# A change to a kernel

A Trainium2 kernel in raw Bass. Each change is traced through the code before it is run; then its result is given, and at the end why.

## The inputs

The reference program's inputs, by name, type and shape:

~~~text
x: float32 [128, 64, 128]
ctx_1024: float32 [128, 64, 128]
mask_1xS2_if1: int32 [1, 64]
L0_xattn_ln1_g: float32 [128]
L0_xattn_ln1_b: float32 [128]
L0_xattn_w_qkv: float32 [384, 128]
L0_xattn_w_prj1: float32 [128, 128]
L0_xattn_b_prj1: float32 [128]
L0_xattn_ln2_g: float32 [128]
L0_xattn_ln2_b: float32 [128]
L0_xattn_w_q: float32 [128, 128]
L0_xattn_w_kv: float32 [256, 128]
L0_xattn_w_prj2: float32 [128, 128]
L0_xattn_b_prj2: float32 [128]
L0_xattn_ln3_g: float32 [128]
L0_xattn_ln3_b: float32 [128]
L0_xattn_w_fc1: float32 [512, 128]
L0_xattn_b_fc1: float32 [512]
L0_xattn_w_fc2: float32 [128, 512]
L0_xattn_b_fc2: float32 [128]
L1_xattn_norm_w: float32 [128]
L1_xattn_Wq: float32 [128, 128]
L1_xattn_Wkv: float32 [256, 128]
L1_xattn_Wo: float32 [128, 128]
L2_xattn_Wqkv: float32 [128, 384]
L2_xattn_Wo1: float32 [128, 128]
L2_xattn_bo1: float32 [128]
L2_xattn_g1: float32 [128]
L2_xattn_b1: float32 [128]
L2_xattn_Wq: float32 [128, 128]
L2_xattn_Wk: float32 [128, 128]
L2_xattn_Wv: float32 [128, 128]
L2_xattn_Wo2: float32 [128, 128]
L2_xattn_bo2: float32 [128]
L2_xattn_g2: float32 [128]
L2_xattn_b2: float32 [128]
L2_xattn_W1: float32 [128, 512]
L2_xattn_bf1: float32 [512]
L2_xattn_W2: float32 [512, 128]
L2_xattn_bf2: float32 [128]
L2_xattn_g3: float32 [128]
L2_xattn_b3: float32 [128]
L3_xattn_Wqkv: float32 [128, 384]
L3_xattn_bqkv: float32 [384]
L3_xattn_Wos: float32 [128, 128]
L3_xattn_bos: float32 [128]
L3_xattn_Wq: float32 [128, 128]
L3_xattn_bq: float32 [128]
L3_xattn_Wkv: float32 [128, 256]
L3_xattn_bkv: float32 [256]
L3_xattn_Woc: float32 [128, 128]
L3_xattn_boc: float32 [128]
L3_xattn_W1: float32 [128, 512]
L3_xattn_b1: float32 [512]
L3_xattn_W2: float32 [512, 128]
L3_xattn_b2: float32 [128]
~~~

## The kernel

This version passes the check below. Parts that the changes do not touch are left out, as marked.

~~~python
from contextlib import ExitStack
import numpy as np
import concourse.bass as bass
from concourse import mybir
F32 = mybir.dt.float32
BF16 = mybir.dt.bfloat16
I32 = mybir.dt.int32
ALU = mybir.AluOpType
ACT = mybir.ActivationFunctionType
AX_X = mybir.AxisListType.X
P = 128
SEQS, LEN, DIM = 128, 64, 128
HEADS, HD = 16, 8
HID = 512
PAIRS = SEQS * LEN // P
STREAMS = 16
ROUNDS = PAIRS // STREAMS
LAYERS = 7
PER_ROUND = LAYERS * STREAMS
UNITS = PER_ROUND * ROUNDS
QUADS, SLOTS = 4, 4
HALVES = 2
HCH = HID // P
RING = 4
LAG = 1
QKV, TURN_IN, STATS = 2, 3, 4
VALUES, TURN_OUT, OUT = 2, 3, 4
MLP_TURN, UP, DOWN = 5, 6, 7
FIRST = 24
SCALE = float(HD) ** -0.5
MASKED = -1e30
MLP_H_STEP = 5
L0_SELF, L0_CROSS, L1_CROSS, L2_SELF, L2_CROSS, L3_SELF, L3_CROSS = range(LAYERS)
CROSS = {L0_CROSS, L1_CROSS, L2_CROSS, L3_CROSS}
PRE_NORM = {L0_SELF: 1e-5, L0_CROSS: 1e-5, L1_CROSS: 1e-6, L3_SELF: 1e-6, L3_CROSS: 1e-6}
POST_NORM = {L2_SELF: (0, 1e-5), L2_CROSS: (1, 1e-5)}
MLP = {L0_CROSS: 0, L2_CROSS: 1, L3_CROSS: 2}
MLP_PRE_NORM = {L0_CROSS: 1e-5, L3_CROSS: 1e-6}
MLP_POST_NORM = {L2_CROSS: (2, 1e-6)}
GELU = {L0_CROSS: ACT.Gelu, L2_CROSS: ACT.Gelu, L3_CROSS: ACT.Gelu_apprx_tanh}
MASK = {L0_SELF: 0, L2_SELF: 1, L2_CROSS: 2}
QK_BIAS = {L0_SELF: 12, L0_CROSS: 14, L3_SELF: 16, L3_CROSS: 18}
N_BIAS = 20
KV_ROW, KV_HOME = 2 * SLOTS * P, SLOTS - 1
Q_COLS, K_COLS, V_COLS = slice(0, P), slice(P, 2 * P), slice(2 * P, 3 * P)
CTX_TURN, H_TURN, ATTN_TURN, MLP_TURNED = range(4)
def stream_of(j):
    return j % STREAMS
def behind(j):
    return LAG * STREAMS * (j % 2)
def layer_of(j):
    return (j - behind(j)) % PER_ROUND // STREAMS
def round_of(j):
    return (j - behind(j)) // PER_ROUND
def in_program(n):
    return behind(n) <= n < UNITS + behind(n)
def exists(r, j):
    return not isinstance(r, int) or in_program(PER_ROUND * r + j)
def has_mlp(r, j):
    return exists(r, j) and layer_of(j) in MLP
def turns_of(n):
    return [part for part, there in ((H_TURN, in_program(n + TURN_IN)), (ATTN_TURN, in_program(n - TURN_OUT)),
                                     (MLP_TURNED, in_program(n - MLP_TURN) and layer_of(n - MLP_TURN) in MLP))
            if there]
class Norm:
    def __init__(self, sb, name, eps, steps, root):
        self.stats = sb(f"{name}_stats", [P, RING, 6])
        self.mean_var = sb(f"{name}_mean_var", [P, RING, 2])
        self.mean_sq = sb(f"{name}_mean_sq", [P, RING])
        self.var_eps = sb(f"{name}_var_eps", [P, RING])
        self.rstd = sb(f"{name}_rstd", [P, RING])
        self.normed = sb(f"{name}_normed", [P, RING, DIM])
        self.eps, self.steps, self.root = eps, steps, root
class Signal:
    def __init__(self, sem, per_layer=1, ring=1):
        self.sem = sem
        self.per_layer = [per_layer.get(layer, 0) if isinstance(per_layer, dict) else per_layer
                          for layer in range(LAYERS)]
        self.ring = ring
        self.round = STREAMS // ring * sum(self.per_layer)
        self.table = {}
    def total(self, n):
        if n not in self.table:
            self.table[n] = sum(self.per_layer[layer_of(i)] for i in range(n % self.ring, n + 1, self.ring)
                                if in_program(i))
        return self.table[n]
    def at(self, r, j, m=None):
        short = 0 if m is None else m - self.per_layer[layer_of(j)]
        if isinstance(r, int):
            return self.total(PER_ROUND * r + j) + short
        return r * self.round + (self.total(j) + short)
class PhaseSignal:
    def __init__(self, sem, happens):
        self.sem, self.happens = sem, happens
        self.table = {}
    def total(self, n):
        if n not in self.table:
            self.table[n] = sum(self.happens(i) for i in range(-STATS, n + 1))
        return self.table[n]
    def at(self, r, j):
        if isinstance(r, int):
            return self.total(PER_ROUND * r + j)
        return r * PER_ROUND + self.total(j)
def build(nc, a, out):
    ctx = ExitStack()
    with ctx:
        def sb(name, shape, dt=F32):
            return ctx.enter_context(nc.sbuf_tensor(name, shape, dt))
        def sem(name):
            return ctx.enter_context(nc.semaphore(name))
        def signal(name, per_layer=1, ring=1):
            return Signal(sem(name), per_layer, ring)
        ident = sb("ident", [P, P])
        half_ident = sb("half_ident", [P, 2, LEN], BF16)
        half_mask = sb("half_mask", [P, 2, 3, LEN], BF16)
# ... lines 116 to 151 left out
        x = sb("x", [P, STREAMS, DIM])
        x_bias = sb("x_bias", [P, STREAMS, DIM])
        ctx_t = sb("ctx_t", [P, STREAMS, P])
        qkv_rows = sb("qkv_rows", [P, RING, 3, P])
        k_slots = sb("k_slots", [P, RING, SLOTS, P])
        v_ones = sb("v_ones", [P, RING, 2, 32, HEADS // 2])
        zeros = sb("zeros", [P, KV_ROW])
        kv_dram = nc.dram_tensor("kv_dram", (RING, (P + 1) * KV_ROW), F32).ap()
        row_max = sb("row_max", [P, HEADS])
        shifted = sb("shifted", [P, 2, HALVES, 512])
        probs = sb("probs", [P, HALVES, 4, P])
        pv_sb = sb("pv_sb", [P, HALVES, P])
        recip = sb("recip", [P, HEADS])
        attn = sb("attn", [P, 2, DIM])
# ... lines 166 to 169 left out
        rope_a = sb("rope_a", [P, 2, P])
        rope_b = sb("rope_b", [P, 2, P])
        def banks(name, n=1):
            return ctx.enter_context(nc.psum_tensor(name, [P, n, 512] if n > 1 else [P, 512], F32))
# ... lines 174 to 176 left out
        ps_wide = banks("ps_wide")
        ps_turn = banks("ps_turn")
# ... lines 179 to 182 left out
        setup_mem = sem("setup_mem")
# ... lines 184 to 186 left out
        def turns_there(n):
            return 1 if turns_of(n) else 0
# ... lines 189 to 199 left out
        turns_ready = PhaseSignal(sem("turns_ready"), turns_there)
# ... lines 201 to 204 left out
        recip_done = signal("recip_done")
        attn_ready = signal("attn_ready")
        residual_done = signal("residual_done")
        mlp_residual_done = signal("mlp_residual_done", with_mlp)
# ... lines 209 to 211 left out
        pre_steps = signal("pre_steps", {n: 2 if n == L1_CROSS else 1 for n in PRE_NORM})
        rope_steps = signal("rope_steps", {L1_CROSS: 4})
        rope_ready = signal("rope_ready", {L1_CROSS: 1})
        twice = {n: 32 if n == L1_CROSS else 16 for n in range(LAYERS)}
        kv_written = [signal(f"kv_written{c}", twice, RING) for c in range(RING)]
        k_landed = [signal(f"k_landed{c}", 16, RING) for c in range(RING)]
        v_landed = [signal(f"v_landed{c}", 32, RING) for c in range(RING)]
        zeroed = sem("zeroed")
        rows_cleared = sem("rows_cleared")
        probs_ready = signal("probs_ready", HALVES)
        pv_copied = signal("pv_copied")
        turned_copied = PhaseSignal(sem("turned_copied"), turns_there)
        gelu_ready = signal("gelu_ready", with_mlp)
        rows_ready = signal("rows_ready", {n: 1 for n in range(LAYERS) if n != L1_CROSS})
        rope_v_ready = signal("rope_v_ready", {L1_CROSS: 1})
        post_rstd = signal("post_rstd", {n: 5 for n in POST_NORM})
        mlp_rstd = signal("mlp_rstd", {n: 3 for n in MLP_PRE_NORM})
# ... lines 229 to 239 left out
        x_bias_ready = signal("x_bias_ready")
        mlp_x_bias_ready = signal("mlp_x_bias_ready", with_mlp)
        def k_windows(c):
            lead = KV_HOME * P
            rows = kv_dram[c, lead:lead + P * KV_ROW].rearrange("(m x) -> m x", x=SLOTS * KV_ROW)
            return rows[:, 0:SLOTS * (KV_ROW - P)].rearrange("m (s y) -> m s y", s=SLOTS)[:, :, 0:SLOTS * P]
        def kv_rows(c):
            return kv_dram[c, 0:P * KV_ROW].rearrange("(p n x) -> p n x", n=2 * SLOTS, x=P)
        x_dram = a["x"].rearrange("(r n two) t c -> r n (two t) c", two=2, n=STREAMS)
        ctx_dram = a["ctx_1024"].rearrange("(r n two) t c -> r n (two t) c", two=2, n=STREAMS)
        out_dram = out.rearrange("(r n two) t c -> r n (two t) c", two=2, n=STREAMS)
        def of_round(dram, r, s):
            if isinstance(r, int):
                return dram[r, s]
            return dram[bass.ds(r, 1), s, :, :].rearrange("r p c -> (r p) c")
        BODY = range(FIRST, FIRST + PER_ROUND)
        LAST = range(FIRST, PER_ROUND + LAG * STREAMS + DOWN + 2)
        def rounds(eng, phase):
            for j in range(-STATS, FIRST):
                phase(0, j)
            with eng.Fori(0, ROUNDS - 1) as r:
                for j in BODY:
                    phase(r, j)
            for j in LAST:
                phase(ROUNDS - 1, j)
        def pre_source(j):
            return (x_in if layer_of(j) == L0_SELF else x)[:, stream_of(j), :]
        def turned_parts(r, j):
            if isinstance(r, int):
                return turns_of(PER_ROUND * r + j)
            return [H_TURN, ATTN_TURN] + ([MLP_TURNED] if layer_of(j - MLP_TURN) in MLP else [])
        def load_count(r, j):
            return r * 16 + 16 * (round_of(j) + 1)
        def first_round(r, j):
            return isinstance(r, int) and PER_ROUND * r + j < STREAMS + behind(j)
        def attention_x(layer):
            return post_x_ready if layer in POST_NORM else residual_done
        def last_x(layer):
            if layer in MLP:
                return mlp_post_x_ready if layer in MLP_POST_NORM else mlp_residual_done
            return attention_x(layer)
        def col(name, lo=0):
            return a[name][lo:lo + P].unsqueeze(1)
        def row(name):
            return a[name].unsqueeze(0).to_broadcast([P, DIM])
        def chunks(name, n):
            return a[name].rearrange("(n p) c -> p n c", p=P) if n > 1 else a[name]
# ... lines 287 to 299 left out
        N_FIRST = len(loads)
# ... lines 301 to 329 left out
        N_LOADS = len(loads)
        def load_constants(eng, which):
            for n in range(which, N_LOADS, 3):
                done = (first_in_pool if n < N_FIRST else consts_in_pool) if which == 2 else \
                       (first_in if n < N_FIRST else consts_in)
                eng.dma_start(*loads[n]).then_inc(done, 16)
        pool_first, pool_all = len(range(2, N_FIRST, 3)), len(range(2, N_LOADS, 3))
        def wait_first_loads(eng):
            eng.wait_ge(first_in, 16 * (N_FIRST - pool_first))
            eng.wait_ge(first_in_pool, 16 * pool_first)
        def wait_other_loads(eng):
            eng.wait_ge(consts_in, 16 * (N_LOADS - N_FIRST - (pool_all - pool_first)))
            eng.wait_ge(consts_in_pool, 16 * (pool_all - pool_first))
        def by_row(cols):
            return cols.rearrange("p (g d n) -> p g n d", n=SLOTS, d=HD)
        def by_head(cols):
            return cols.rearrange("p (g n d) -> p g n d", n=SLOTS, d=HD)
        def by_parity(cols):
            return cols.rearrange("p (e d h) -> p h e d", e=2, d=HD)
        def by_pair(cols):
            return cols.rearrange("p (h e d) -> p h e d", e=2, d=HD)
        scaled_to = [(by_row(w_q[:, 0, :]), 0), (by_row(w_k[:, 0, :]), 0), (by_parity(w_v[:, 0, :]), 0),
# ... lines 352 to 356 left out
        def setup_psum(n):
            bank = ps_scores[:, n // 4, :] if n < 4 * QUADS else ps_scores_t[:, :]
            return bank[:, (n % 4) * P:(n % 4 + 1) * P]
        N_MEM = 13
        STORED_0 = 1
        with nc.Block() as block:
            @block.sync
            def _(sp):
                load_constants(sp, 0)
                def spread(r, j):
                    c = j % RING
                    rows = kv_rows(c)
                    if layer_of(j) == L1_CROSS:
                        sp.wait_ge(rope_ready.sem, rope_ready.at(r, j))
                        sp.dma_start(rows[:, KV_HOME, :], qkv_rows[:, c, 1, :]).then_inc(kv_written[c].sem, 16)
                        sp.wait_ge(rope_v_ready.sem, rope_v_ready.at(r, j))
                        sp.dma_start(rows[:, KV_HOME + SLOTS, :], qkv_rows[:, c, 2, :]).then_inc(kv_written[c].sem, 16)
                    else:
                        sp.wait_ge(rows_ready.sem, rows_ready.at(r, j))
                        sp.dma_start(rows[:, KV_HOME::SLOTS, :], qkv_rows[:, c, 1:3, :]).then_inc(kv_written[c].sem, 16)
                    sp.wait_ge(kv_written[c].sem, kv_written[c].at(r, j))
                    sp.dma_start(k_slots[:, c, :, :], k_windows(c)).then_inc(k_landed[c].sem, 16)
                    v_home = rows[:, KV_HOME + SLOTS, :].rearrange("(b k) x -> k b x", b=2)
                    for e in range(2):
                        sp.dma_start(v_ones[64 * e:64 * e + 64, c, :, HD * e:HD * e + HD, :],
                                     v_home[:, :, 64 * e:64 * e + 64]).then_inc(v_landed[c].sem, 16)
                def load_next(r, j, n):
                    s = stream_of(j)
                    sp.wait_ge(x_bias_ready.sem, x_bias_ready.at(r, j))
                    sp.dma_start(x_in[:, s, :], of_round(x_dram, n, s)).then_inc(x_loaded[s], 16)
                    sp.wait_ge(turns_ready.sem, turns_ready.at(r, j - TURN_IN))
                    sp.dma_start(ctx_in[:, s, :], of_round(ctx_dram, n, s)).then_inc(ctx_loaded[s], 16)
                def store(r, j, n):
                    s = stream_of(j)
                    sp.wait_ge(mlp_residual_done.sem, mlp_residual_done.at(r, j))
                    sp.dma_start(of_round(out_dram, n, s), x[:, s, :]).then_inc(stored[s], 16)
                sp.wait_ge(zeroed, 1)
                for c in range(RING):
                    sp.dma_start(kv_rows(c).rearrange("p n x -> p (n x)"), zeros[:, :]).then_inc(rows_cleared, 16)
                for s in [*range(0, STREAMS, 2), *range(1, STREAMS, 2)]:
                    sp.dma_start(x_in[:, s, :], x_dram[0, s]).then_inc(x_loaded[s], 16)
                    sp.dma_start(ctx_in[:, s, :], ctx_dram[0, s]).then_inc(ctx_loaded[s], 16)
                sp.wait_ge(rows_cleared, 16 * RING)
                def phase(r, j, this, following):
                    if exists(r, j + QKV):
                        spread(r, j + QKV)
                    i = j - FIRST
                    if following is not None and i >= 0 and layer_of(i) == L0_SELF and in_program(i):
                        load_next(r, i, following)
                    i = j - DOWN - 1
                    if exists(r, i) and layer_of(i) == L3_CROSS:
                        store(r, i, this)
                for j in range(-STATS, FIRST):
                    phase(0, j, 0, None)
                with sp.Fori(0, ROUNDS - 1) as r:
                    this, following = sp.snap(r + 0), sp.snap(r + 1)
                    for j in BODY:
                        phase(r, j, this, following)
                for j in LAST:
                    phase(ROUNDS - 1, j, ROUNDS - 1, None)
                for s in range(STREAMS):
                    sp.wait_ge(stored[s], 16 * ROUNDS + STORED_0)
            @block.gpsimd
            def _(pool):
                load_constants(pool, 2)
                pool.memset(zeros[:, :], 0.0).then_inc(zeroed, 1)
                pool.memset(b_o_rows[:, L1_CROSS, :], 0.0).then_inc(setup_mem, 1)
                pool.memset(biases[:, N_BIAS - len(QK_BIAS) * 2:], 0.0).then_inc(setup_mem, 1)
                pool.memset(bias_wide[:, :], 0.0).then_inc(setup_mem, 1)
# ... lines 426 to 431 left out
                def inverse_root(r, j, norm):
                    b = j % RING
                    var = norm.mean_sq[:, b:b + 1] if layer_of(j) == L1_CROSS else norm.mean_var[:, b, 1:2]
                    pool.wait_ge(norm.steps.sem, norm.steps.at(r, j))
                    pool.tensor_tensor(norm.var_eps[:, b:b + 1], var, eps[norm.eps[layer_of(j)]][:, :],
                                       ALU.add).then_inc(norm.root.sem, 1)
                    pool.wait_ge(norm.root.sem, norm.root.at(r, j, 1))
                    pool.tensor_tensor(norm.rstd[:, b:b + 1], norm.var_eps[:, b:b + 1], minus_half[:, :],
                                       ALU.pow).then_inc(norm.root.sem, 1)
                def normalised(r, j, norm, src, rms=False):
                    b = j % RING
                    if not rms:
                        pool.tensor_tensor(norm.normed[:, b, :], src, norm.mean_var[:, b, 0:1]
                                           .to_broadcast([P, DIM]), ALU.subtract).then_inc(norm.root.sem, 1)
                        src = norm.normed[:, b, :]
                    pool.wait_ge(norm.root.sem, norm.root.at(r, j, 2 if rms else 3))
                    return pool.tensor_tensor(norm.normed[:, b, :], src, norm.rstd[:, b:b + 1]
                                              .to_broadcast([P, DIM]), ALU.mult)
                def pre_norm_end(r, j):
                    layer = layer_of(j)
                    if layer in PRE_NORM:
                        inverse_root(r, j, pre_norm)
                        normalised(r, j, pre_norm, pre_source(j), rms=layer == L1_CROSS) \
                            .then_inc(h_ready.sem, 1)
                def mlp_norm_end(r, j):
                    if layer_of(j) in MLP_PRE_NORM:
                        inverse_root(r, j, mlp_norm)
                        normalised(r, j, mlp_norm, x[:, stream_of(j), :]) \
                            .then_inc(mlp_h_ready.sem, MLP_H_STEP)
                def post_norm_end(r, j, norm, g, ready):
                    s, b = stream_of(j), j % RING
                    inverse_root(r, j, norm)
                    normalised(r, j, norm, x[:, s, :]).then_inc(norm.root.sem, 1)
                    pool.wait_ge(norm.root.sem, norm.root.at(r, j, 4))
                    pool.tensor_tensor(norm.normed[:, b, :], norm.normed[:, b, :], post_g[:, g, :],
                                       ALU.mult).then_inc(norm.root.sem, 1)
                    pool.wait_ge(norm.root.sem, norm.root.at(r, j, 5))
                    pool.tensor_tensor(x[:, s, :], norm.normed[:, b, :], post_b[:, g, :],
                                       ALU.add).then_inc(ready.sem, 1)
                def attention_bias(r, j):
                    layer, s = layer_of(j), stream_of(j)
                    if layer == L0_SELF:
                        pool.wait_ge(x_loaded[s], load_count(r, j))
                        src = x_in
                        if not first_round(r, j):
# ... lines 477 to 483 left out
                def mlp_bias(r, j):
                    layer, s = layer_of(j), stream_of(j)
                    pool.wait_ge(attention_x(layer).sem, attention_x(layer).at(r, j))
                    pool.tensor_tensor(x_bias[:, s, :], x[:, s, :], b_2_rows[:, MLP[layer], :],
                                       ALU.add).then_inc(mlp_x_bias_ready.sem, 1)
                def phase(r, j):
                    out, down = j - OUT, j - DOWN
                    if exists(r, j + 1):
                        attention_bias(r, j + 1)
                    if exists(r, down) and layer_of(down) in MLP_POST_NORM:
                        post_norm_end(r, down, mlp_post_norm, MLP_POST_NORM[layer_of(down)][0], mlp_post_x_ready)
                    if exists(r, out) and layer_of(out) in POST_NORM:
                        post_norm_end(r, out, post_norm, POST_NORM[layer_of(out)][0], post_x_ready)
                    if has_mlp(r, out):
                        mlp_norm_end(r, out)
                        mlp_bias(r, out)
                    if exists(r, j + STATS):
                        pre_norm_end(r, j + STATS)
                rounds(pool, phase)
            @block.scalar
            def _(act):
                load_constants(act, 1)
                wait_other_loads(act)
                act.wait_ge(setup_mem, N_MEM)
                act.wait_ge(setup_dve, SETUP_DVE)
                def copy_turned(r, j):
                    act.wait_ge(turns_ready.sem, turns_ready.at(r, j))
                    if exists(r, j + TURN_IN) and layer_of(j + TURN_IN) == L0_SELF:
                        nc.scalar.copy(ctx_t[:, stream_of(j + TURN_IN), :], ps_turn[:, 0:P]).then_inc(ctx_turned, 1)
                    parts = turned_parts(r, j)
                    lo, hi = parts[0], parts[-1] + 1
                    nc.scalar.copy(turned[:, lo:hi, :], ps_turn[:, lo * P:hi * P]
                                   .rearrange("p (n t) -> p n t", t=P)).then_inc(turned_copied.sem, 1)
                def copy_rows(r, j):
                    act.wait_ge(qkv_ready.sem, qkv_ready.at(r, j))
                    nc.scalar.copy(qkv_rows[:, j % RING, :, :], ps_wide[:, 0:3 * P]
                                   .rearrange("p (n t) -> p n t", t=P)).then_inc(rows_ready.sem, 1)
                def copy_rope_v(r, j):
                    act.wait_ge(qkv_ready.sem, qkv_ready.at(r, j))
                    nc.scalar.copy(qkv_rows[:, j % RING, 2, :], ps_turn[:, 0:P]).then_inc(rope_v_ready.sem, 1)
                def copy_pv(r, j):
                    act.wait_ge(pv_ready.sem, pv_ready.at(r, j))
                    nc.scalar.copy(pv_sb[:, :, :], ps_out[:, 0:256].rearrange("p (u t) -> p u t", u=2)) \
                        .then_inc(pv_copied.sem, 1)
                def gelus(r, j):
                    act.wait_ge(hidden_ready.sem, hidden_ready.at(r, j))
                    nc.scalar.activation(gelu[:, :, :], ps_wide[:, :].rearrange("p (c t) -> p c t", c=HCH),
                                         GELU[layer_of(j)]).then_inc(gelu_ready.sem, 1)
                def exps(r, j, u):
                    act.wait_ge(scores_t_ready.sem, scores_t_ready.at(r, j, u + 1))
                    nc.scalar.activation(probs[:, u, :, :], ps_scores_t[:, :]
                                         .rearrange("p (h t) -> p h t", h=4), ACT.Exp,
                                         scale=SCALE).then_inc(probs_ready.sem, 1)
                def phase(r, j):
                    if exists(r, j - VALUES):
                        copy_pv(r, j - VALUES)
                    if exists(r, j - 1):
                        exps(r, j - 1, 0)
                    if exists(r, j + QKV):
                        if layer_of(j + QKV) == L1_CROSS:
                            copy_rope_v(r, j + QKV)
                        else:
                            copy_rows(r, j + QKV)
                    if exists(r, j - 1):
                        exps(r, j - 1, 1)
                    if has_mlp(r, j - UP):
                        gelus(r, j - UP)
                    if turned_parts(r, j):
                        copy_turned(r, j)
                rounds(act, phase)
            @block.tensor
            def _(pe):
# ... lines 556 to 563 left out
                ins.then_inc(setup_pe, 1)
                pe.wait_ge(setup_dve, SETUP_WIDE)
                for i, layer in enumerate((0, 5, 6)):
                    nc.tensor.matmul(ps_turn[:, i * P:(i + 1) * P], b_v_wide[:, i, :], w_o[:, layer, :],
                                     start=True, stop=True)
                ins = nc.tensor.matmul(ps_turn[:, 384:388], order[:, :], natural_b[:, :], start=True, stop=True)
                ins.then_inc(setup_pe, 1)
                pe.wait_ge(setup_dve, SETUP_BIAS)
                nc.tensor.transpose(ps_out[:, 0:P], bias_wide[:, :], ident[:, :]).then_inc(setup_pe, 1)
                pe.wait_ge(setup_dve, SETUP_DVE)
                pe.wait_ge(setup_mem, N_MEM)
                def scores(r, j):
                    layer, c = layer_of(j), j % RING
                    if layer == L1_CROSS:
                        pe.wait_ge(rope_ready.sem, rope_ready.at(r, j))
                    pe.wait_ge(k_landed[c].sem, k_landed[c].at(r, j))
                    pe.wait_ge(shifted_ready.sem, shifted_ready.at(r, j - 1))
                    for g in range(QUADS):
                        rows = slice(32 * g, 32 * g + 32)
                        for b in range(2):
                            ins = nc.tensor.matmul(ps_scores[64 * b:64 * b + 64, g, 0:256],
                                                   qkv_rows[rows, c, 0, 64 * b:64 * b + 64],
                                                   k_slots[rows, c, :, 64 * b:64 * b + 64],
                                                   start=True, stop=layer not in MASK)
                    if layer in MASK:
                        for half in range(2):
                            for g in range(QUADS):
                                rows = slice(32 * g, 32 * g + 32)
                                for b in range(2):
                                    ins = nc.tensor.matmul(ps_scores[64 * b:64 * b + 64, g, 0:256],
                                                           half_ident[rows, half, :],
                                                           half_mask[rows, half, MASK[layer], :].unsqueeze(1)
                                                           .to_broadcast([32, SLOTS, LEN]),
                                                           start=False, stop=half == 1)
                    ins.then_inc(scores_ready.sem, 1)
                def values(r, j):
                    c = j % RING
                    pe.wait_ge(v_landed[c].sem, v_landed[c].at(r, j))
                    pe.wait_ge(attn_ready.sem, attn_ready.at(r, j - 1))
                    pe.wait_ge(probs_ready.sem, probs_ready.at(r, j))
                    for u in range(HALVES):
                        for b in range(2):
                            for h in range(4):
                                ins = nc.tensor.matmul(ps_out[32 * h:32 * h + 32,
                                                              u * P + 64 * b:u * P + 64 * b + 64],
                                                       v_ones[:, c, b, :, 4 * u + h],
                                                       probs[:, u, h, 64 * b:64 * b + 64], start=True, stop=True)
                    ins.then_inc(pv_ready.sem, 1)
                def transposes(r, j, u):
                    pe.wait_ge(shifted_ready.sem, shifted_ready.at(r, j, u + 1))
                    if u:
                        pe.wait_ge(probs_ready.sem, probs_ready.at(r, j, 1))
                    for h in range(4):
                        ins = nc.tensor.transpose(ps_scores_t[:, h * P:(h + 1) * P],
                                                  shifted[:, j % 2, u, h * P:(h + 1) * P], ident[:, :])
                    ins.then_inc(scores_t_ready.sem, 1)
                def turned_free(r, j):
                    pe.wait_ge(turned_copied.sem, turned_copied.at(r, j - 1))
                def wide_read(r, j):
                    if exists(r, j):
                        if layer_of(j) == L1_CROSS:
                            pe.wait_ge(rope_steps.sem, rope_steps.at(r, j))
                        else:
                            pe.wait_ge(rows_ready.sem, rows_ready.at(r, j))
                def qkv(r, j):
                    layer = layer_of(j)
# ... lines 630 to 649 left out
                def residuals_read(r, j):
                    pe.wait_ge(residual_done.sem, residual_done.at(r, j - OUT))
                    pe.wait_ge(mlp_residual_done.sem, mlp_residual_done.at(r, j - DOWN))
                def mlp_down(r, j):
                    pe.wait_ge(gelu_ready.sem, gelu_ready.at(r, j))
                    for c in range(HCH):
                        ins = nc.tensor.matmul(ps_turn[:, 256:384], gelu[:, c, :], w_2[:, MLP[layer_of(j)], c, :],
                                               start=c == 0, stop=c == HCH - 1)
                    ins.then_inc(mlp_y_ready.sem, 1)
                def project(r, j):
                    nc.tensor.matmul(ps_turn[:, P:2 * P], turned[:, ATTN_TURN, :], w_o[:, layer_of(j), :],
                                     start=True, stop=True).then_inc(y_ready.sem, 1)
                def pv_t(r, j):
                    pe.wait_ge(pv_copied.sem, pv_copied.at(r, j))
                    for u in range(HALVES):
                        ins = nc.tensor.transpose(ps_out[:, 256 + u * P:256 + (u + 1) * P], pv_sb[:, u, :],
                                                  ident[:, :])
                    ins.then_inc(pv_t_ready.sem, 1)
# ... lines 668 to 677 left out
                def turns(r, j):
# ... lines 679 to 681 left out
                    if has_mlp(r, j - MLP_TURN):
                        unit = j - MLP_TURN
                        layer = layer_of(unit)
                        if layer in MLP_PRE_NORM:
                            pe.wait_ge(mlp_h_ready.sem, mlp_h_ready.at(r, unit))
                            src = mlp_norm.normed[:, unit % RING, :]
                        else:
                            pe.wait_ge(attention_x(layer).sem, attention_x(layer).at(r, unit))
                            src = x[:, stream_of(unit), :]
                        ins = nc.tensor.transpose(ps_turn[:, 384:512], src, ident[:, :])
                    if exists(r, j + TURN_IN):
                        unit = j + TURN_IN
                        layer, s = layer_of(unit), stream_of(unit)
                        if layer in PRE_NORM:
                            pe.wait_ge(h_ready.sem, h_ready.at(r, unit))
                            src = pre_norm.normed[:, unit % RING, :]
                        else:
                            if layer_of(unit - STREAMS) in POST_NORM:
                                pe.wait_ge(post_x_ready.sem, post_x_ready.at(r, unit - STREAMS))
                            src = x[:, s, :]
                        if layer == L0_SELF:
                            pe.wait_ge(ctx_loaded[s], load_count(r, unit))
                            nc.tensor.transpose(ps_turn[:, 0:P], ctx_in[:, s, :], ident[:, :])
                        ins = nc.tensor.transpose(ps_turn[:, P:2 * P], src, ident[:, :])
                    if exists(r, j - TURN_OUT):
                        ins = nc.tensor.transpose(ps_turn[:, 256:384], attn[:, (j - TURN_OUT) % 2, :], ident[:, :])
                    ins.then_inc(turns_ready.sem, 1)
                def phase(r, j):
                    if exists(r, j):
                        scores(r, j)
                    if exists(r, j - VALUES):
                        values(r, j - VALUES)
                    if exists(r, j - 1):
                        transposes(r, j - 1, 0)
                    turned_free(r, j)
                    if not turned_parts(r, j - 1):
                        residuals_read(r, j - 1)
                    if has_mlp(r, j - DOWN):
                        mlp_down(r, j - DOWN)
                    if exists(r, j - OUT):
                        project(r, j - OUT)
                    if exists(r, j + QKV):
                        qkv(r, j + QKV)
                    if exists(r, j - VALUES):
                        pv_t(r, j - VALUES)
                    if exists(r, j - 1):
                        transposes(r, j - 1, 1)
                    if has_mlp(r, j - UP):
                        mlp_up(r, j - UP)
                    if turned_parts(r, j):
                        turns(r, j)
                rounds(pe, phase)
            @block.vector
            def _(dve):
                v = nc.vector
                for rows, one, zero in ((slice(0, 64), 16, 24), (slice(64, 128), 24, 16)):
                    v.memset(v_ones[rows, :, :, one:one + HD, :], 1.0).then_inc(setup_mem, 1)
                    v.memset(v_ones[rows, :, :, zero:zero + HD, :], 0.0).then_inc(setup_mem, 1)
                    v.memset(v_ones[rows, :, :, 24 - one:32 - one, :], 0.0).then_inc(setup_mem, 1)
                wait_first_loads(dve)
                for s in range(STREAMS):
                    v.memset(x[:, s, 0:1], 0.0).then_inc(stored[s], STORED_0)
                done = [0]
                def step(ins):
                    done[0] += 1
                    ins.then_inc(setup_dve, 1)
                def settle():
                    dve.wait_ge(setup_dve, done[0])
                dve.wait_ge(setup_pe, 1)
                def like(dst, src):
                    if len(dst.shape) == 2:
                        return src
                    return by_pair(src) if dst.shape[2] == 2 else by_head(src)
# ... lines 755 to 842 left out
                def mlp_norm_begin(r, j):
                    if layer_of(j) in MLP_PRE_NORM:
                        dve.wait_ge(residual_done.sem, residual_done.at(r, j))
                        dve.wait_ge(mlp_h_ready.sem, mlp_h_ready.at(r, j - RING))
                        norm_begin(r, j, mlp_norm, x[:, stream_of(j), :])
# ... lines 848 to 851 left out
                    def two(t):
                        return t.rearrange("p (b t) -> p b t", b=2)
# ... lines 854 to 857 left out
                                        ALU.mult).then_inc(rope_steps.sem, 1)
                def rope_sum(r, j):
                    dve.wait_ge(rope_steps.sem, rope_steps.at(r, j))
                    v.tensor_tensor(qkv_rows[:, j % RING, 0:2, :], rope_a[:, :, :], rope_b[:, :, :],
                                    ALU.add).then_inc(rope_ready.sem, 1)
                def maxima(r, j):
                    dve.wait_ge(scores_ready.sem, scores_ready.at(r, j))
                    v.tensor_reduce(row_max[:, :].rearrange("p (g n) -> p g n", n=SLOTS),
                                    ps_scores[:, :, 0:256].rearrange("p g (n k) -> p g n k", k=LEN),
                                    AX_X, ALU.max).then_inc(max_done.sem, 1)
                def shift(r, j, u):
                    dve.wait_ge(max_done.sem, max_done.at(r, j))
                    v.tensor_tensor(shifted[:, j % 2, u, :].rearrange("p (g n k) -> p g n k", n=SLOTS, k=LEN),
                                    ps_scores[:, 2 * u:2 * u + 2, 0:256].rearrange("p g (n k) -> p g n k", k=LEN),
                                    row_max[:, 8 * u:8 * u + 8].rearrange("p (g n) -> p g n", n=SLOTS).unsqueeze(3)
                                    .to_broadcast([P, 2, SLOTS, LEN]), ALU.subtract).then_inc(shifted_ready.sem, 1)
                def normalise(r, j):
                    dve.wait_ge(pv_t_ready.sem, pv_t_ready.at(r, j))
                    view = ps_out[:, 256:512].rearrange("p (h w e d) -> p h w e d", w=2, e=2, d=HD)
                    v.reciprocal(recip[:, :].rearrange("p (h e) -> p h e", e=2),
                                 view[:, :, 1, :, 0]).then_inc(recip_done.sem, 1)
                    dve.wait_ge(recip_done.sem, recip_done.at(r, j))
                    v.tensor_tensor(attn[:, j % 2, :].rearrange("p (h e d) -> p h e d", e=2, d=HD), view[:, :, 0, :, :],
                                    recip[:, :].rearrange("p (h e) -> p h e", e=2).unsqueeze(3)
                                    .to_broadcast([P, HEADS // 2, 2, HD]), ALU.mult).then_inc(attn_ready.sem, 1)
                def residual(r, j):
                    layer, s = layer_of(j), stream_of(j)
# ... lines 885 to 905 left out
                def phase(r, j):
                    rope = exists(r, j + QKV) and layer_of(j + QKV) == L1_CROSS
                    if exists(r, j):
                        maxima(r, j)
                        shift(r, j, 0)
                    if has_mlp(r, j - DOWN):
                        mlp_residual(r, j - DOWN)
                    if exists(r, j - OUT):
                        residual(r, j - OUT)
                    if rope:
                        rope_products(r, j + QKV)
                    if exists(r, j):
                        shift(r, j, 1)
                    if exists(r, j - VALUES):
                        normalise(r, j - VALUES)
                    if rope:
                        rope_sum(r, j + QKV)
                    if has_mlp(r, j - OUT):
                        mlp_norm_begin(r, j - OUT)
                    if exists(r, j + STATS):
                        pre_norm_begin(r, j + STATS)
                rounds(dve, phase)
SETUP_RAW_T = 8
SETUP_WIDE = SETUP_RAW_T + 9 + 11 + 4 + 3
SETUP_BIAS = SETUP_WIDE + 4 + 12 + 10 + 1 + 11 + 1 + 3
SETUP_DVE = SETUP_BIAS + 3 + 7
# ... lines 932 to 934 left out
    half = HD // 2
# ... lines 936 to 946 left out
def kernel(**inputs):
# ... lines 948 to 951 left out
    for name, value in {**inputs, **constants()}.items():
        value = np.ascontiguousarray(value)
        arrays[f"in_{name}"] = value
        aps[name] = nc.dram_tensor(f"in_{name}", value.shape, mybir.dt.from_np(value.dtype),
                                   kind="ExternalInput").ap()
    out = nc.dram_tensor("out_0", (SEQS, LEN, DIM), F32, kind="ExternalOutput").ap()
# ... lines 958 to 961 left out
~~~

## The check

Each version is built for the chip and then run in the instruction-level simulator with its race detector on. The run must end, and the outputs must be finite and agree with the reference within bounds. A version can fail by a data race, a semaphore race, a deadlock, NaN or inf, wrong values, a read of memory that it has not written, or a refusal by the build. The simulator fills memory that was never written with NaN and refuses most reads of bytes that still belong to an earlier tile.

## Change 1, to the kernel above

~~~diff
--- before.py
+++ after.py
@@ -22,8 +22,10 @@
 HALVES = 2
 HCH = HID // P
 RING = 4
+FAR = 8
+V_COLUMNS = 4 * HD
 LAG = 1
-QKV, TURN_IN, STATS = 2, 3, 4
+QKV, TURN_IN, STATS = 3, 4, 5
 VALUES, TURN_OUT, OUT = 2, 3, 4
 MLP_TURN, UP, DOWN = 5, 6, 7
 FIRST = 24
@@ -41,7 +43,7 @@
 MASK = {L0_SELF: 0, L2_SELF: 1, L2_CROSS: 2}
 QK_BIAS = {L0_SELF: 12, L0_CROSS: 14, L3_SELF: 16, L3_CROSS: 18}
 N_BIAS = 20
-KV_ROW, KV_HOME = 2 * SLOTS * P, SLOTS - 1
+K_ROW, K_HOME = SLOTS * P, (SLOTS - 1) * P
 Q_COLS, K_COLS, V_COLS = slice(0, P), slice(P, 2 * P), slice(2 * P, 3 * P)
 CTX_TURN, H_TURN, ATTN_TURN, MLP_TURNED = range(4)
 def stream_of(j):
@@ -152,11 +154,12 @@
         x = sb("x", [P, STREAMS, DIM])
         x_bias = sb("x_bias", [P, STREAMS, DIM])
         ctx_t = sb("ctx_t", [P, STREAMS, P])
-        qkv_rows = sb("qkv_rows", [P, RING, 3, P])
+        qk_rows = sb("qk_rows", [P, RING, 2, P])
+        v_rows = sb("v_rows", [P, FAR, 2, HEADS // 2, V_COLUMNS])
         k_slots = sb("k_slots", [P, RING, SLOTS, P])
-        v_ones = sb("v_ones", [P, RING, 2, 32, HEADS // 2])
-        zeros = sb("zeros", [P, KV_ROW])
-        kv_dram = nc.dram_tensor("kv_dram", (RING, (P + 1) * KV_ROW), F32).ap()
+        v_ones = sb("v_ones", [P, FAR, 2, HEADS // 2, V_COLUMNS])
+        zeros = sb("zeros", [P, K_ROW])
+        k_dram = nc.dram_tensor("k_dram", (RING, (P + 1) * K_ROW), F32).ap()
         row_max = sb("row_max", [P, HEADS])
         shifted = sb("shifted", [P, 2, HALVES, 512])
         probs = sb("probs", [P, HALVES, 4, P])
@@ -212,17 +215,16 @@
         pre_steps = signal("pre_steps", {n: 2 if n == L1_CROSS else 1 for n in PRE_NORM})
         rope_steps = signal("rope_steps", {L1_CROSS: 4})
         rope_ready = signal("rope_ready", {L1_CROSS: 1})
-        twice = {n: 32 if n == L1_CROSS else 16 for n in range(LAYERS)}
-        kv_written = [signal(f"kv_written{c}", twice, RING) for c in range(RING)]
+        k_written = [signal(f"k_written{c}", 16, RING) for c in range(RING)]
         k_landed = [signal(f"k_landed{c}", 16, RING) for c in range(RING)]
-        v_landed = [signal(f"v_landed{c}", 32, RING) for c in range(RING)]
+        v_landed = [signal(f"v_landed{c}", 64, FAR) for c in range(FAR)]
         zeroed = sem("zeroed")
         rows_cleared = sem("rows_cleared")
         probs_ready = signal("probs_ready", HALVES)
         pv_copied = signal("pv_copied")
         turned_copied = PhaseSignal(sem("turned_copied"), turns_there)
         gelu_ready = signal("gelu_ready", with_mlp)
-        rows_ready = signal("rows_ready", {n: 1 for n in range(LAYERS) if n != L1_CROSS})
+        rows_ready = signal("rows_ready", {n: 2 for n in range(LAYERS) if n != L1_CROSS})
         rope_v_ready = signal("rope_v_ready", {L1_CROSS: 1})
         post_rstd = signal("post_rstd", {n: 5 for n in POST_NORM})
         mlp_rstd = signal("mlp_rstd", {n: 3 for n in MLP_PRE_NORM})
@@ -240,11 +242,15 @@
         x_bias_ready = signal("x_bias_ready")
         mlp_x_bias_ready = signal("mlp_x_bias_ready", with_mlp)
         def k_windows(c):
-            lead = KV_HOME * P
-            rows = kv_dram[c, lead:lead + P * KV_ROW].rearrange("(m x) -> m x", x=SLOTS * KV_ROW)
-            return rows[:, 0:SLOTS * (KV_ROW - P)].rearrange("m (s y) -> m s y", s=SLOTS)[:, :, 0:SLOTS * P]
-        def kv_rows(c):
-            return kv_dram[c, 0:P * KV_ROW].rearrange("(p n x) -> p n x", n=2 * SLOTS, x=P)
+            rows = k_dram[c, K_HOME:K_HOME + P * K_ROW]
+            return bass.AP(tensor=rows.tensor, offset=rows.offset,
+                           ap=[[SLOTS * K_ROW, P // SLOTS], [K_ROW - P, SLOTS], [1, SLOTS * P]])
+        def k_rows(c):
+            return k_dram[c, 0:P * K_ROW].rearrange("(p x) -> p x", x=K_ROW)
+        def v_pairs(f):
+            wide = v_rows[:, f, :, :, :]
+            step = wide.ap[1][0] + HD
+            return bass.AP(tensor=wide.tensor, offset=wide.offset, ap=[wide.ap[0], [step, 2], wide.ap[2], [1, HD]])
         x_dram = a["x"].rearrange("(r n two) t c -> r n (two t) c", two=2, n=STREAMS)
         ctx_dram = a["ctx_1024"].rearrange("(r n two) t c -> r n (two t) c", two=2, n=STREAMS)
         out_dram = out.rearrange("(r n two) t c -> r n (two t) c", two=2, n=STREAMS)
@@ -345,7 +351,7 @@
         def by_head(cols):
             return cols.rearrange("p (g n d) -> p g n d", n=SLOTS, d=HD)
         def by_parity(cols):
-            return cols.rearrange("p (e d h) -> p h e d", e=2, d=HD)
+            return cols.rearrange("p (e h d) -> p h e d", e=2, d=HD)
         def by_pair(cols):
             return cols.rearrange("p (h e d) -> p h e d", e=2, d=HD)
         scaled_to = [(by_row(w_q[:, 0, :]), 0), (by_row(w_k[:, 0, :]), 0), (by_parity(w_v[:, 0, :]), 0),
@@ -363,23 +369,26 @@
             @block.sync
             def _(sp):
                 load_constants(sp, 0)
+                def rows_out(r, j):
+                    c, f = j % RING, j % FAR
+                    rope = layer_of(j) == L1_CROSS
+                    if rope:
+                        sp.wait_ge(rope_ready.sem, rope_ready.at(r, j))
+                    else:
+                        sp.wait_ge(rows_ready.sem, rows_ready.at(r, j, 1))
+                    sp.dma_start(k_rows(c)[:, K_HOME:], qk_rows[:, c, 1, :]).then_inc(k_written[c].sem, 16)
+                    if rope:
+                        sp.wait_ge(rope_v_ready.sem, rope_v_ready.at(r, j))
+                    else:
+                        sp.wait_ge(rows_ready.sem, rows_ready.at(r, j))
+                    for e in range(2):
+                        for b in range(2):
+                            sp.dma_start(v_ones[64 * e:64 * e + 64, f, b, :, :], v_rows[64 * b:64 * b + 64, f, e, :, :]) \
+                                .then_inc(v_landed[f].sem, 16)
                 def spread(r, j):
                     c = j % RING
-                    rows = kv_rows(c)
-                    if layer_of(j) == L1_CROSS:
-                        sp.wait_ge(rope_ready.sem, rope_ready.at(r, j))
-                        sp.dma_start(rows[:, KV_HOME, :], qkv_rows[:, c, 1, :]).then_inc(kv_written[c].sem, 16)
-                        sp.wait_ge(rope_v_ready.sem, rope_v_ready.at(r, j))
-                        sp.dma_start(rows[:, KV_HOME + SLOTS, :], qkv_rows[:, c, 2, :]).then_inc(kv_written[c].sem, 16)
-                    else:
-                        sp.wait_ge(rows_ready.sem, rows_ready.at(r, j))
-                        sp.dma_start(rows[:, KV_HOME::SLOTS, :], qkv_rows[:, c, 1:3, :]).then_inc(kv_written[c].sem, 16)
-                    sp.wait_ge(kv_written[c].sem, kv_written[c].at(r, j))
+                    sp.wait_ge(k_written[c].sem, k_written[c].at(r, j))
                     sp.dma_start(k_slots[:, c, :, :], k_windows(c)).then_inc(k_landed[c].sem, 16)
-                    v_home = rows[:, KV_HOME + SLOTS, :].rearrange("(b k) x -> k b x", b=2)
-                    for e in range(2):
-                        sp.dma_start(v_ones[64 * e:64 * e + 64, c, :, HD * e:HD * e + HD, :],
-                                     v_home[:, :, 64 * e:64 * e + 64]).then_inc(v_landed[c].sem, 16)
                 def load_next(r, j, n):
                     s = stream_of(j)
                     sp.wait_ge(x_bias_ready.sem, x_bias_ready.at(r, j))
@@ -392,14 +401,16 @@
                     sp.dma_start(of_round(out_dram, n, s), x[:, s, :]).then_inc(stored[s], 16)
                 sp.wait_ge(zeroed, 1)
                 for c in range(RING):
-                    sp.dma_start(kv_rows(c).rearrange("p n x -> p (n x)"), zeros[:, :]).then_inc(rows_cleared, 16)
+                    sp.dma_start(k_rows(c), zeros[:, :]).then_inc(rows_cleared, 16)
                 for s in [*range(0, STREAMS, 2), *range(1, STREAMS, 2)]:
                     sp.dma_start(x_in[:, s, :], x_dram[0, s]).then_inc(x_loaded[s], 16)
                     sp.dma_start(ctx_in[:, s, :], ctx_dram[0, s]).then_inc(ctx_loaded[s], 16)
                 sp.wait_ge(rows_cleared, 16 * RING)
                 def phase(r, j, this, following):
+                    if exists(r, j + QKV - 1):
+                        spread(r, j + QKV - 1)
                     if exists(r, j + QKV):
-                        spread(r, j + QKV)
+                        rows_out(r, j + QKV)
                     i = j - FIRST
                     if following is not None and i >= 0 and layer_of(i) == L0_SELF and in_program(i):
                         load_next(r, i, following)
@@ -450,6 +461,8 @@
                 def pre_norm_end(r, j):
                     layer = layer_of(j)
                     if layer in PRE_NORM:
+                        if isinstance(r, int):
+                            pool.wait_ge(turns_ready.sem, turns_ready.at(r, j - RING - TURN_IN))
                         inverse_root(r, j, pre_norm)
                         normalised(r, j, pre_norm, pre_source(j), rms=layer == L1_CROSS) \
                             .then_inc(h_ready.sem, 1)
@@ -516,11 +529,14 @@
                                    .rearrange("p (n t) -> p n t", t=P)).then_inc(turned_copied.sem, 1)
                 def copy_rows(r, j):
                     act.wait_ge(qkv_ready.sem, qkv_ready.at(r, j))
-                    nc.scalar.copy(qkv_rows[:, j % RING, :, :], ps_wide[:, 0:3 * P]
-                                   .rearrange("p (n t) -> p n t", t=P)).then_inc(rows_ready.sem, 1)
+                    nc.scalar.copy(qk_rows[:, j % RING, :, :], ps_wide[:, 0:2 * P].rearrange("p (n t) -> p n t", t=P)) \
+                        .then_inc(rows_ready.sem, 1)
+                    nc.scalar.copy(v_pairs(j % FAR), ps_wide[:, V_COLS].rearrange("p (e h d) -> p e h d", e=2, d=HD)) \
+                        .then_inc(rows_ready.sem, 1)
                 def copy_rope_v(r, j):
                     act.wait_ge(qkv_ready.sem, qkv_ready.at(r, j))
-                    nc.scalar.copy(qkv_rows[:, j % RING, 2, :], ps_turn[:, 0:P]).then_inc(rope_v_ready.sem, 1)
+                    nc.scalar.copy(v_pairs(j % FAR), ps_turn[:, 0:P].rearrange("p (e h d) -> p e h d", e=2, d=HD)) \
+                        .then_inc(rope_v_ready.sem, 1)
                 def copy_pv(r, j):
                     act.wait_ge(pv_ready.sem, pv_ready.at(r, j))
                     nc.scalar.copy(pv_sb[:, :, :], ps_out[:, 0:256].rearrange("p (u t) -> p u t", u=2)) \
@@ -579,26 +595,26 @@
                     pe.wait_ge(k_landed[c].sem, k_landed[c].at(r, j))
                     pe.wait_ge(shifted_ready.sem, shifted_ready.at(r, j - 1))
                     for g in range(QUADS):
-                        rows = slice(32 * g, 32 * g + 32)
+                        of_g = slice(32 * g, 32 * g + 32)
                         for b in range(2):
                             ins = nc.tensor.matmul(ps_scores[64 * b:64 * b + 64, g, 0:256],
-                                                   qkv_rows[rows, c, 0, 64 * b:64 * b + 64],
-                                                   k_slots[rows, c, :, 64 * b:64 * b + 64],
+                                                   qk_rows[of_g, c, 0, 64 * b:64 * b + 64],
+                                                   k_slots[of_g, c, :, 64 * b:64 * b + 64],
                                                    start=True, stop=layer not in MASK)
                     if layer in MASK:
                         for half in range(2):
                             for g in range(QUADS):
-                                rows = slice(32 * g, 32 * g + 32)
+                                of_g = slice(32 * g, 32 * g + 32)
                                 for b in range(2):
                                     ins = nc.tensor.matmul(ps_scores[64 * b:64 * b + 64, g, 0:256],
-                                                           half_ident[rows, half, :],
-                                                           half_mask[rows, half, MASK[layer], :].unsqueeze(1)
+                                                           half_ident[of_g, half, :],
+                                                           half_mask[of_g, half, MASK[layer], :].unsqueeze(1)
                                                            .to_broadcast([32, SLOTS, LEN]),
                                                            start=False, stop=half == 1)
                     ins.then_inc(scores_ready.sem, 1)
                 def values(r, j):
-                    c = j % RING
-                    pe.wait_ge(v_landed[c].sem, v_landed[c].at(r, j))
+                    f = j % FAR
+                    pe.wait_ge(v_landed[f].sem, v_landed[f].at(r, j))
                     pe.wait_ge(attn_ready.sem, attn_ready.at(r, j - 1))
                     pe.wait_ge(probs_ready.sem, probs_ready.at(r, j))
                     for u in range(HALVES):
@@ -606,7 +622,7 @@
                             for h in range(4):
                                 ins = nc.tensor.matmul(ps_out[32 * h:32 * h + 32,
                                                               u * P + 64 * b:u * P + 64 * b + 64],
-                                                       v_ones[:, c, b, :, 4 * u + h],
+                                                       v_ones[:, f, b, 4 * u + h, :],
                                                        probs[:, u, h, 64 * b:64 * b + 64], start=True, stop=True)
                     ins.then_inc(pv_ready.sem, 1)
                 def transposes(r, j, u):
@@ -704,6 +720,8 @@
                             nc.tensor.transpose(ps_turn[:, 0:P], ctx_in[:, s, :], ident[:, :])
                         ins = nc.tensor.transpose(ps_turn[:, P:2 * P], src, ident[:, :])
                     if exists(r, j - TURN_OUT):
+                        if not exists(r, j - VALUES):
+                            pe.wait_ge(attn_ready.sem, attn_ready.at(r, j - TURN_OUT))
                         ins = nc.tensor.transpose(ps_turn[:, 256:384], attn[:, (j - TURN_OUT) % 2, :], ident[:, :])
                     ins.then_inc(turns_ready.sem, 1)
                 def phase(r, j):
@@ -734,10 +752,9 @@
             @block.vector
             def _(dve):
                 v = nc.vector
-                for rows, one, zero in ((slice(0, 64), 16, 24), (slice(64, 128), 24, 16)):
-                    v.memset(v_ones[rows, :, :, one:one + HD, :], 1.0).then_inc(setup_mem, 1)
-                    v.memset(v_ones[rows, :, :, zero:zero + HD, :], 0.0).then_inc(setup_mem, 1)
-                    v.memset(v_ones[rows, :, :, 24 - one:32 - one, :], 0.0).then_inc(setup_mem, 1)
+                for e in range(2):
+                    for at, value in ((HD - HD * e, 0.0), (2 * HD + HD * e, 1.0), (3 * HD - HD * e, 0.0)):
+                        v.memset(v_rows[:, :, e, :, at:at + HD], value).then_inc(setup_mem, 1)
                 wait_first_loads(dve)
                 for s in range(STREAMS):
                     v.memset(x[:, s, 0:1], 0.0).then_inc(stored[s], STORED_0)
@@ -858,7 +875,7 @@
                                         ALU.mult).then_inc(rope_steps.sem, 1)
                 def rope_sum(r, j):
                     dve.wait_ge(rope_steps.sem, rope_steps.at(r, j))
-                    v.tensor_tensor(qkv_rows[:, j % RING, 0:2, :], rope_a[:, :, :], rope_b[:, :, :],
+                    v.tensor_tensor(qk_rows[:, j % RING, :, :], rope_a[:, :, :], rope_b[:, :, :],
                                     ALU.add).then_inc(rope_ready.sem, 1)
                 def maxima(r, j):
                     dve.wait_ge(scores_ready.sem, scores_ready.at(r, j))
~~~

### Trace

1. Diff in order.
- Constants: FAR=8, V_COLUMNS=32, QKV/TURN_IN/STATS 2,3,4 become 3,4,5; K_ROW=512, K_HOME=384.
- Buffers: qkv_rows splits into qk_rows (ring 4) and v_rows (ring 8); v_ones takes ring 8 with columns innermost; zeros and the DRAM scratch hold K only.
- Signals: k_written 16 per unit, v_landed 64 per unit over 8 semaphores, rows_ready 2 per unit.
- Access patterns: k_windows and v_pairs built by hand; by_parity now (e h d).
- sync: rows_out(j+3) and spread(j+2).
- gpsimd: a turns_ready wait in pre_norm_end.
- scalar: two copies per unit, and v_pairs for rope.
- tensor: renamed reads, ring-8 V, an attn_ready wait in turns.
- vector: memsets of v_rows; rope_sum writes qk_rows.

2. K scratch bounds. The base is 384, and `[[2048,32],[384,4],[1,512]]` ends at 384+63488+1152+511 = 65535. The clear through `k_rows(c)` writes 0..65535, so every byte read has been written. Row p=4m+s has its home at 2048m+512s relative to the base, which is 128s inside window s. The next row's home would sit at 128s+512, past the window, and the previous one ends at 128s-384, at or below 0. Each partition therefore gets its K in slot s and zeros elsewhere.

3. v_pairs. `v_rows[:, f, :, :, :]` has steps 4096, 256, 32, 1, so step is 264. Parity e, pair h, element d go to 256e+32h+8e+d, at most 495 of 512, with partitions only in dim 0 as the Trainium skill's SBUF page requires. Memsets: e=0 fills 8:16 zero, 16:24 one, 24:32 zero; e=1 fills 0:8 zero, 24:32 one, 16:24 zero. Data occupies the remaining eight, so all 32 are written.

4. Who orders those memsets before the DMA reads? Six increments of setup_mem remain (2 times 3, formerly 2 times 3), so N_MEM=13 still holds. ACT does `act.wait_ge(setup_mem, N_MEM)` before any copy, and SP waits for ACT's rows_ready or rope_v_ready.

5. V value order. Weights land as e*64+h*8+d, and the copies read `(e h d)`. The four DMAs send v_rows[64b+k, f, e] to v_ones[64e+k, f, b], covering both halves and both b completely. values takes `v_ones[:, f, b, 4 * u + h, :]`, 32 columns in order (w e d), as normalise's view expects. Bias lines are partly hidden; the `like` branch keys on shape[2]==2, which is unchanged.

6. qk_rows with distance 3 over ring 4. In phase j, unit j+3 writes slot (j-1)%4. Its last PE reader is scores(j-1), in phase j-1. The K DMA for j-1 precedes k_windows by `sp.wait_ge(k_written...)`, and scores(j-1) waits k_landed. qkv(j+3) comes later on PE, where matmuls complete in program order, and ACT waits qkv_ready. For rope, DVE's maxima(j) has waited on scores_ready(j). Ordered in every case.

7. k_slots and k_dram. spread(j+2) overwrites the slot of j-2; its k_written chain comes from qkv(j+2) in phase j-1, after scores(j-2). rows_out(j+3) overwrites DRAM read for j-1, landed before scores(j-1). First trips: rows_out(0) at phase -3, spread(0) at -2, scores(0) at 0. Last trip: unit 463 gets rows_out at 460, spread at 461, scores at 463, inside LAST.

8. Ring 8 for V. Unit j+3 in phase j takes the slot of j-5. values(j-5) ran in phase j-3 after waiting v_landed, so both the DMA read of v_rows and the PE read of v_ones are over before qkv(j+3). Ring 4 would have met j-1, whose values come in phase j+1, so the doubling is what makes this hold.

9. Counts. v_landed round is 16//8*7*64 = 896 = 14 units of 64; k_written round is 4*7*16. `rows_ready.at(r, j, 1)` gives total minus 1, the first ACT copy; the full count covers the second. wide_read waits the full count. No later DMA can add to a v_landed semaphore before its wait, by step 8.

10. Is there a cycle? SP phase j waits on k_written from phase j-1, then on rows of phase j. PE scores(j+1) needs spread(j+1) from SP phase j-1. Rope rows need DVE phase j after normalise(j-2), which needs PE phase j only. The new pool wait at phase p names turns(p-3); those need h_ready(p+1), from pool phase p-4. No cycle appears.

11. Parity in the prologue. With QKV=3 and TURN_IN=4, even units are turned in even phases and their outputs in odd phases. Unit 4's normed slot is now rewritten at phase -1, before maxima exists; unit 0 was turned at phase -4, and `turns_ready.at(r, j - RING - TURN_IN)` asks exactly for that. In the loop, DVE's maxima(p) already follows turns(p-1), and pool waits DVE's steps. attn in odd phases lacks values(j-2); the added attn_ready wait closes that.

12. Does the same shift expose norm stats? DVE starts unit 4 at phase -1, while pool may still read mean_var of unit 0. The wait would lie in pre_norm_begin, which is left out; its sibling mlp_norm_begin waits `mlp_h_ready.at(r, j - RING)`. This stays undecided.

13. Epilogue, n=451: H and MLP exist but ATTN (unit 448) does not, so copy_turned reads 1:4. Columns 256:384 hold older written data; `turned_free` orders later PE writes, and no project reads that part then. At 455, mlp_up follows qkv(457) of phase 454, and unit 458 does not exist, so wide_read would skip it. turned_copied(454) comes after copy_rows on ACT, and turned_free(455) waits for it.

14. Space: -6144+4096+16384+8192-2048 = +20480 bytes per partition. The total cannot be formed, but the printed buffers leave wide room. Operands: the ACT copies are 4-D from PSUM to SBUF, and the DMAs avoid PSUM.

15. Forecast: no printed line yields a fault. The riskiest new access is the early rewrite of pre_norm.normed for unit 4, closed by the added turns_ready wait; the residual doubt is the unseen stats ordering of step 12, which would be a data race. Passing is the expected result.

Verdict before the run: it passes the check (chance of passing: 82 in 100).

### Result

The version passed the check.

## Why change 1 passed

A near version failed with a data race:

~~~text
RaceCondition: Single-core race (core 0)
READ(attn) without proper synchronization with prior op WRITE(attn) which is DVE instruction #125, but this READ is only synchronized with DVE instructions through #123.
Prior Instruction I-27831 : DVE TensorTensor wait:S[recip_done]>=1 out=[dt.float32@attn_set:[[256, 128], [1, 128]]] in=[dt.float32@ps_out_set+256:[[512, 128], [32, 8], [1, 16]], dt.float32@recip_set:[[16, 128], [1, 16], [0, 8]]] op=AluOpType.mult  update:S[attn_ready]++1
[cut]
~~~

From that version to this one:

~~~diff
--- before.py
+++ after.py
@@ -721,4 +721,6 @@
                         ins = nc.tensor.transpose(ps_turn[:, P:2 * P], src, ident[:, :])
                     if exists(r, j - TURN_OUT):
+                        if not exists(r, j - VALUES):
+                            pe.wait_ge(attn_ready.sem, attn_ready.at(r, j - TURN_OUT))
                         ins = nc.tensor.transpose(ps_turn[:, 256:384], attn[:, (j - TURN_OUT) % 2, :], ident[:, :])
                     ins.then_inc(turns_ready.sem, 1)
~~~

The tightest place is `attn`. At phase 3 only even units run, so `turns` transposes unit 0's `attn[:, (j - TURN_OUT) % 2, :]`, while `exists(r, j - VALUES)` asks for unit 1, which is not in the program. `values`, with its `attn_ready.at(r, j - 1)` wait, is therefore skipped.

In the passing kernel TURN_IN=3 made phase 3 also turn unit 6. Its `h_ready` wait led through Pool to `pre_norm_begin`, which `phase` places after `normalise` on Vector. With TURN_IN=4 the counterpart is unit 7, which is absent, so that cover is gone. The added `pe.wait_ge(attn_ready.sem, attn_ready.at(r, j - TURN_OUT))` replaces it.

The near version lacks only those two lines. Its message names the multiply that writes `attn` at offset 0 after `recip_done>=1`, unit 0, as DVE #125, with the read ordered only through #123. Likely #123 is `shift(2, 1)`, which `transposes(2, 1)` awaits, followed by the reciprocal and the multiply.

The rule, from the message, is that a wait met by an earlier Vector instruction does not cover a later one. The same wait serves the tail: at phase 452 unit 449 is turned and unit 450 does not exist. Near version on a chip: not run.

The trace in hindsight. The forecast was right. Step 11 decided it: it saw that `values(j-2)` is missing in odd prologue phases and closed the gap with the added attn_ready wait, exactly what the near run tests. Step 15 ranked the `pre_norm.normed` rewrite as riskiest instead.

Step 14 is false in "the ACT copies are 4-D": the `qk_rows` copy is 3-D (`p n t`); only the V copies are 4-D. Its 20480 bytes recount correctly, but "wide room" was a guess, settled by the build. The window end 65535, step 264 and totals 896 and 16 per unit also recount.

Step 12 rested on the left-out pre_norm_begin; the pass settles its doubt for the simulator only. Steps 4, 5 and 13 leaned partly on left-out setup and `mlp_up` lines.

To carry over. When a pipeline offset changes parity, list for each read in the prologue and tail which waits came only from neighbouring work guarded by `exists`, and check that each skipped wait has a replacement.
